# A change to a kernel

A Trainium2 kernel in raw Bass. Each change is traced through the code before it is run; then its result is given, and at the end why.

## The inputs

From the reference program:

~~~python
kernel_name = 'mk_prb_d2_jaxref_r4_c51c51'
~~~

The reference program's inputs, by name, type and shape:

~~~text
L0_attn_x: float32 [4, 2048, 256]
L0_attn_causal_mask: bool [1, 1, 512, 512]
L0_attn_W_qkv: float32 [256, 768]
L0_attn_W_out: float32 [256, 256]
L0_ffn_weight: float32 [256, 256]
L0_ffn_alpha: float32 [1]
L0_ffn_bias: float32 [256]
L1_attn_Wq: float32 [256, 256]
L1_attn_bq: float32 [256]
L1_attn_Wk: float32 [256, 64]
L1_attn_bk: float32 [64]
L1_attn_Wv: float32 [256, 64]
L1_attn_bv: float32 [64]
L1_attn_Wo: float32 [256, 256]
L1_attn_bo: float32 [256]
L1_ffn_gate_w: float32 [256, 8]
L1_ffn_Wu: float32 [8, 256, 64]
L1_ffn_Wv: float32 [8, 256, 64]
L1_ffn_Wo: float32 [8, 64, 256]
~~~

## The kernel

This version passes the check below. Parts that the changes do not touch are left out, as marked.

~~~python
from contextlib import ExitStack
import concourse.bass as bass
from concourse import mybir
F32 = mybir.dt.float32
BF16 = mybir.dt.bfloat16
U32 = mybir.dt.uint32
ALU = mybir.AluOpType
ACT = mybir.ActivationFunctionType
AX_X = mybir.AxisListType.X
P = 128
B, S, D = 4, 2048, 256
H, HD = 16, 16
KV = 4
G = H // KV
E, R = 8, 64
ER = E * R
C = D // P
TILES = S // P
W = 2
PAIRS = TILES // W
QB = 512
QT = S // QB
RB = QB // P
KC = S // P
UNITS = QT * KV * G
SUBS = KC * G
PARTS = 6
ROWS = PARTS * HD
MROW = ROWS
HB = 32
# ... lines 31 to 37 stand in the diff
    with ctx:
        def sb(name, shape, dt=F32):
            return ctx.enter_context(nc.sbuf_tensor(name, shape, dt))
        def sem(name):
# ... lines 42 to 55 stand in the diff
        eps_ln = sb("eps_ln", [P, 1])
# ... lines 57 to 63 stand in the diff
        tsum = sb("tsum", [P, 1])
        delta = sb("delta", [P, 2])
        ident = sb("ident", [P, P])
# ... lines 67 to 73 stand in the diff
        v1 = sb("v1", [P, KC, KV, HB])
        xres = sb("xres", [P, TILES, D])
        def per_tile(name, shape, dt=F32):
            return [sb(f"{name}{j}", shape, dt) for j in range(W)]
        xin = per_tile("xin", [P, D])
        x1 = per_tile("x1", [P, D])
# ... lines 80 to 86 left out
        phiqx = per_tile("phiqx", [P, 8 * P])
        am = per_tile("am", [P, H * P])
        vaug = per_tile("vaug", [P, H, HB])
        state = [sb(f"state{j}", [P, C * 8 * HB]) for j in range(W)]
        osb = per_tile("osb", [P, KV * P])
        xn2T = per_tile("xn2T", [P, C, P])
        qkv = per_tile("qkv", [P, QKV1 + E])
        top8 = per_tile("top8", [P, 8])
# ... lines 95 to 106 stand in the diff
        part = [[am[j][:].bitcast(BF16)[:, 6 * ER + i * NQK:6 * ER + (i + 1) * NQK] for i in range(3)] for j in range(W)]
        qtok = [phiqx[j][:].bitcast(BF16)[:, 0:H * ROWS].rearrange("p (h s d) -> p h s d", h=H, d=HD) for j in range(W)]
        ktok = [phiqx[j][:].bitcast(BF16)[:, H * ROWS:(H + KV) * ROWS].rearrange("p (h s d) -> p h s d", h=KV, d=HD)
# ... lines 110 to 135 stand in the diff
            return (rel // G) % KV, rel % G, qt + rel // BU
        def tile_numbers(eng, b, p):
            return [eng.snap(b * TILES + p * W + (j + 1)) for j in range(W)]
        block = ctx.enter_context(nc.Block())
        x_flat = x.rearrange("b s d -> (b s) d")
# ... lines 141 to 151 stand in the diff
                at += n
            at = 0
            for w, n in ((bq, D), (bk, KV * HD), (bv, KV * HD)):
                loads.append((bias1_row[:, at:at + n], w.partition_broadcast(P)))
                at += n
            for c in range(C):
                for w, dst in ((Wu, wu), (Wve, wve)):
                    loads.append((dst[:, c, :].rearrange("p (e r) -> p e r", e=E),
                                  w[:, c * P:(c + 1) * P, :].rearrange("e p r -> p e r")))
# ... lines 161 to 174 stand in the diff
                    for j in range(W):
                        sp.wait_ge(s["xb"], n[j])
                        sp.dma_start(xin[j][:], x_flat[bass.ds((n[j] - 1) * P, P), :]).then_inc(s_x_in[j], 16)
                with sp.Fori(0, QT) as qt:
                    for r in range(RB):
                        n = sp.snap(b * TILES + qt * RB + (r + 1))
                        sp.wait_ge(s["y"], n + 1)
                        sp.dma_start(out_flat[bass.ds((n - 1) * P, P), :], ytile[r % W][:]).then_inc(s_st_out[r % W], 16)
            for j in range(W):
                sp.wait_ge(s_st_out[j], 16 * (B * TILES // W + 1))
# ... lines 185 to 193 stand in the diff
            g.memset(ones[:], 1.0).then_inc(s["filled"], 1)
            g.memset(ident[:], 0.0).then_inc(s["filled"], 1)
# ... lines 196 to 202 stand in the diff
            for i in range(2):
# ... lines 204 to 210 stand in the diff
            g.affine_select(out=causal[:], in_=causal[:], compare_op=ALU.is_ge, fill=0.0, base=0,
# ... lines 212 to 219 stand in the diff
            pool.wait_ge(s["const"], 8)
            g.affine_select(out=head_rows[:], in_=head_rows[:], compare_op=ALU.is_ge, fill=0.0, base=HD - 1,
                            pattern=[[HD, 8]], channel_multiplier=-1).then_inc(s["const"], 1)
            pool.wait_ge(s["const"], CONSTS)
            pool.wait_ge(s["w_all"], 16 * LOADS)
            with pool.Fori(0, B) as b:
                g.memset(state[0][:], 0.0).then_inc(s["state"], 1)
                with pool.Fori(0, PAIRS) as p:
# ... lines 228 to 248 left out
                    g.tensor_tensor(state[1][:], state[0][:], osb[0][:], ALU.add).then_inc(s["state"], 1)
                    pool.wait_ge(s["state"], n[0] + (b + 1))
                    pool.wait_ge(s["um"], n[1])
                    pool.wait_ge(s["ot_ps"], n[0])
                    g.tensor_tensor(state[0][:], state[1][:], osb[1][:], ALU.add).then_inc(s["state"], 1)
                    for j in range(W):
                        pool.wait_ge(s["mv2"], n[j])
                        g.tensor_tensor(rstd[j][:], mv[j][:, 1:2], eps_ln[:], ALU.add).then_inc(s["veps2"], 1)
# ... lines 257 to 262 stand in the diff
                        q1 = part[j][1][:, 0:D].rearrange("p (h d) -> p h d", d=HD)
                        k = [part[j][i][:, D:NQK].rearrange("p (h d) -> p h d", d=HD) for i in range(3)]
                        for slot in (3, 4):
                            g.tensor_scalar(qtok[j][:, :, slot, :], q1, 1.0, None, ALU.mult).then_inc(s["qtok_p"], 1)
                        for slot, i in ((0, 0), (3, 0), (5, 0), (1, 1), (4, 1)):
# ... lines 268 to 275 left out
                    for j in range(W):
                        pool.wait_ge(s["sv"], n[j])
                        pool.wait_ge(s["gw"], n[j])
                        sv = su[j].rearrange("p (e r) -> p e r", e=E)
                        g.tensor_tensor(sv, sv, g1[j][:].unsqueeze(2).broadcast_to([P, E, R]), ALU.mult).then_inc(s["sg"], 1)
# ... lines 281 to 284 left out
                    g.tensor_tensor(mtok[i][:, :, 0:1], mmax[i][:].unsqueeze(2), minus_one[:].unsqueeze(2), ALU.mult).then_inc(s["m1"], 1)
# ... lines 286 to 289 left out
                    g.tensor_tensor(mtok[i][:, :, 1:2], mrest[:].unsqueeze(2), minus_one[:].unsqueeze(2), ALU.mult).then_inc(s["m2"], 1)
# ... lines 291 to 301 left out
        def _(act):
# ... lines 303 to 307 left out
            with act.Fori(0, B) as b:
                with act.Fori(0, PAIRS) as p:
# ... lines 310 to 327 left out
                    for j in range(W):
                        act.wait_ge(s["phikT_ps"], n[j])
                        a.activation(phikT[j], bk_(j, 0)[:, 0:D].rearrange("p (c q) -> p c q", c=C), ACT.Copy
                                     ).then_inc(s["phikT"], 1)
                    for j in range(W):
                        act.wait_ge(s["ot_ps"], n[j])
# ... lines 334 to 345 stand in the diff
                                     part[j][0][:, 0:D].rearrange("p (h d) -> p h d", d=HD).unsqueeze(2).broadcast_to([P, H, 3, HD]),
                                     ACT.Copy)
                        act.wait_ge(s["part2"], n[j])
                        a.activation(qtok[j][:, :, 5, :], part[j][2][:, 0:D].rearrange("p (h d) -> p h d", d=HD), ACT.Copy
                                     ).then_inc(s["qtok_a"], 1)
                    for j in range(W):
                        act.wait_ge(s["dv"], n[j])
                        a.activation(gt[j][:, 1:2], gt[j][:, 0:1], ACT.Exp).then_inc(s["edv"], 1)
                    for j in range(W):
                        act.wait_ge(s["sT_ps"], n[j])
                        a.activation(sT[j], bk_(j, 3).rearrange("p (c q) -> p c q", q=P), ACT.Copy).then_inc(s["sT"], 1)
# ... lines 357 to 389 stand in the diff
            raw = am[0][:, 0:C * D]
            mag = am[1][:, 0:C * D]
            a_gt = am[0][:, C * D:2 * C * D]
            tern = am[1][:, C * D:2 * C * D]
            dve.wait_ge(s["w_small"], 32)
            v.scalar_tensor_tensor(out=mag, in0=raw, scalar=-1.0, in1=raw, op0=ALU.mult, op1=ALU.max).then_inc(s["abs_set"], 1)
# ... lines 396 to 398 left out
            v.tensor_scalar(delta[:, 0:1], bk_(0, 1)[:, 0:1], 1.0 / (D * D), 0.7, ALU.mult, ALU.mult).then_inc(s["delta_set"], 1)
            dve.wait_ge(s["delta_set"], 1)
            v.tensor_scalar(delta[:, 1:2], delta[:, 0:1], -1.0, None, ALU.mult).then_inc(s["ndelta"], 1)
            v.tensor_scalar(a_gt, raw, delta[:, 0:1], None, ALU.is_gt).then_inc(s["above"], 1)
            dve.wait_ge(s["ndelta"], 1)
            dve.wait_ge(s["above"], 1)
            v.scalar_tensor_tensor(out=tern, in0=raw, scalar=delta[:, 1:2], in1=a_gt, op0=ALU.is_lt, op1=ALU.subtract,
                                   reverse1=True).then_inc(s["above"], 1)
            dve.wait_ge(s["above"], 2)
            v.tensor_scalar(tern, tern, alpha_col[:], None, ALU.mult).then_inc(s["above"], 1)
            v.memset(kaug[MROW:P, :, :], 0.0).then_inc(s["k_rows"], 1)
# ... lines 410 to 418 stand in the diff
            v.memset(spare[:, 3:4], 0.0).then_inc(s["mx"], MX_RING)
            v.memset(spare[:, 4:5], 0.0).then_inc(s["m2"], UNIT_RING)
            v.memset(spare[:, 5:6], 0.0).then_inc(s["mT_ps"], UNIT_RING)
            v.memset(spare[:, 8:9], 0.0).then_inc(s["mT"], 1)
# ... lines 423 to 429 stand in the diff
            def norm(j, n, src, k):
                sfx = "" if k == 1 else "2"
                return sfx
            with dve.Fori(0, B) as b:
                with dve.Fori(0, PAIRS) as p:
# ... lines 435 to 468 left out
                    for half in range(C):
                        for j in range(W):
                            for q in (2 * half, 2 * half + 1):
                                dve.wait_ge(s["at_ps"], (n[0] - 1) * 4 + (half * 2 * W + 2 * j + q % 2 + 1))
                                v.tensor_tensor(am3[j][:, 4 * q:4 * q + 4, :],
                                                bk_(j, (1, 2, 0, 3)[q]).rearrange("p (h q) -> p h q", h=4),
# ... lines 475 to 484 stand in the diff
                        v.tensor_tensor(x1[j][:], x1[j][:], bk_(j, 0)[:, 0:D], ALU.add).then_inc(s["x1"], 1)
                    layer_norm(x1, "st2", "mv2", "rstd2", "xn2", lambda j: dve.wait_ge(s["x1"], n[j]))
                    for j in range(W):
                        dve.wait_ge(s["prj_ps"], n[j])
                        v.tensor_tensor(qkv[j][:], bk_(j, 2)[:, 0:QKV1 + E], bias1_row[:], ALU.add).then_inc(s["qkv"], 1)
# ... lines 490 to 503 left out
                    for j in range(W):
                        v.tensor_tensor(gt[j][:, 0:1], top8[j][:, 1:2], top8[j][:, 0:1], ALU.subtract).then_inc(s["dv"], 1)
                    for j in range(W):
                        dve.wait_ge(s["part1"], n[j])
                        v.tensor_tensor(part[j][2], qkv[j][:, 0:NQK], part[j][1], ALU.subtract).then_inc(s["part2"], 1)
                    for j in range(W):
# ... lines 510 to 527 stand in the diff
                        v.tensor_tensor(su[j], su[j], bk_(j, 0), ALU.mult).then_inc(s["sv"], 1)
                    for j in range(W):
                        dve.wait_ge(s["gsum"], n[j])
                        v.reciprocal(gt[j][:, 3:4], gt[j][:, 2:3]).then_inc(s["w1st"], 1)
                    for j in range(W):
# ... lines 533 to 545 left out
                        v.tensor_tensor(g1[j][:], g1[j][:], g2[j][:], ALU.add).then_inc(s["gw"], 1)
# ... lines 547 to 552 left out
                                      bk_(j, 2).bitcast(BF16).rearrange("p (h q) -> p h q", h=8)[0:ROWS]).then_inc(s["qb"], 1)
                    for j in range(W):
                        dve.wait_ge(s["kt_ps"], n[j])
                        v.tensor_copy(kaug[0:ROWS, :, bass.ds(tok[j], P)],
                                      bk_(j, 1).bitcast(BF16)[0:ROWS, 0:KV * P].rearrange("p (h q) -> p h q", h=KV)
# ... lines 558 to 563 stand in the diff
                    dve.wait_ge(s["mx_ps"], first + (k + 1))
                    v.reduce_max(mx[i][:, k // 4, k % 4:k % 4 + 1], bank[MX_BANK[k % MX_RING]][:], AX_X).then_inc(s["mx"], 1)
                def unit_maximum(unit, first, i):
                    dve.wait_ge(s["mx"], first + (16 + MX_RING))
# ... lines 568 to 609 stand in the diff
            mm = t.matmul
            pe.wait_ge(s["const"], CONSTS)
            pe.wait_ge(s["sum_set"], 1)
            mm(bk_(0, 1)[:, 0:1], ones[:], tsum[:], start=True, stop=True).then_inc(s["total_ps"], 1)
            pe.wait_ge(s["above"], 3)
            for c in range(C):
                for o in range(C):
                    last = t.transpose(bk_(0, 0)[:, c * D + o * P:c * D + (o + 1) * P],
# ... lines 618 to 622 left out
            with pe.Fori(0, B) as b:
                with pe.Fori(0, PAIRS) as p:
# ... lines 625 to 659 left out
                    for j in range(W):
# ... lines 661 to 664 left out
                               start=g == 0, stop=False, skip_group_check=True)
                        for g in range(KV):
                            for h in range(G):
                                last = mm(bk_(j, 1)[HB * h:HB * (h + 1), g * P:(g + 1) * P], vaug[j][:, G * g + h, :],
                                          am3[j][:, G * g + h, :], start=False, stop=True, skip_group_check=True)
# ... lines 670 to 683 stand in the diff
                        for c in range(C):
                            last = t.transpose(bk_(j, 1)[:, c * P:(c + 1) * P], xn[j][:, c * P:(c + 1) * P], ident[:])
                        last.then_inc(s["xn2T_ps"], 1)
                    for j in range(W):
                        pe.wait_ge(s["xn2T"], n[j])
                        for c in range(C):
                            last = mm(bk_(j, 2)[:, 0:QKV1 + E], xn2T[j][:, c, :], w1[:, c, :], start=c == 0, stop=c == C - 1)
                        last.then_inc(s["prj_ps"], 1)
                    for j in range(W):
                        for w, dst, sm in ((wu, 3, "u_ps"), (wve, 0, "ve_ps")):
                            for c in range(C):
                                last = mm(bk_(j, dst), xn2T[j][:, c, :], w[:, c, :], start=c == 0, stop=c == C - 1)
                            last.then_inc(s[sm], 1)
                    def to_rows(j, bank_, tok, heads):
                        dst = bk_(j, bank_).bitcast(BF16)
                        for i, h in enumerate(heads):
                            last = t.transpose(dst[0:ROWS, i * P:(i + 1) * P], tok[j][:, h, 0:PARTS, :].rearrange("p s d -> p (s d)"),
# ... lines 701 to 712 left out
                    for j in range(W):
                        pe.wait_ge(s["sg"], n[j])
                        for c in range(ER // P):
                            last = t.transpose(bk_(j, 3)[:, c * P:(c + 1) * P], su[j][:, c * P:(c + 1) * P], ident[:])
                        last.then_inc(s["sT_ps"], 1)
                    for j in range(W):
                        pe.wait_ge(s["sT"], n[j])
                        for c in range(ER // P):
                            last = mm(bk_(j, 0)[:, 0:D], sT[j][:, c, :], woe[:, c, :], start=c == 0, stop=c == ER // P - 1)
                        last.then_inc(s["y1_ps"], 1)
                def maxima(first, gg, h, qt, k):
# ... lines 724 to 745 stand in the diff
                            last = mm(bank[O_BANK][HB * h:HB * (h + 1), :], v1[:, kc, g, :], probs[(G * kc + h) % (2 * G)],
                                      start=kc == 0, stop=kc == KC - 1, skip_group_check=True)
                        last.then_inc(s["av"], 1)
# ... lines 749 to 786 stand in the diff
                    first = pe.snap((b * UNITS + rel) * 16)
# ... lines 788 to 797 stand in the diff
        "L1_ffn_gate_w", "L1_ffn_Wu", "L1_ffn_Wv", "L1_ffn_Wo"]
def kernel(**inputs):
    import numpy as _np
    import concourse.bacc as _bacc
# ... lines 802 to 805 left out
    for name in _INS:
        a = _np.ascontiguousarray(inputs[name])
        arrays[f"in_{name}_dram"] = a
        args.append(nc.dram_tensor(f"in_{name}_dram", a.shape, _mybir.dt.from_np(a.dtype), kind="ExternalInput").ap())
    args.append(nc.dram_tensor("out_0_dram", (B, S, D), _mybir.dt.float32, kind="ExternalOutput").ap())
# ... lines 811 to 813 left out
~~~

## The check

Each version is built for the chip and then run in the instruction-level simulator with its race detector on. The run must end, and the outputs must be finite and agree with the reference within bounds. A version can fail by a data race, a semaphore race, a deadlock, NaN or inf, wrong values, a read of memory that it has not written, or a refusal by the build. The simulator fills memory that was never written with NaN and refuses most reads of bytes that still belong to an earlier tile.

## Change 1, to the kernel above

~~~diff
--- before.py
+++ after.py
@@ -31,7 +31,7 @@
 QKV1 = D + 2 * KV * HD
 EPS_LN = 1e-5
 EPS_DEN = 1e-6
-LOADS = 23
+LOADS = 17
 CONSTS = 9
 def two_layers(nc, x, W_qkv, W_out, W_tern, alpha, bias0, Wq, bq, Wk, bk, Wv, bv, Wo, bo, gate_w, Wu, Wve, Woe, out):
     ctx = ExitStack()
@@ -42,14 +42,15 @@
             return ctx.enter_context(nc.semaphore(name))
         bank = [ctx.enter_context(nc.psum_tensor(f"bank{i}", [P, 512], F32)) for i in range(8)]
         wqkv = sb("wqkv", [P, C, 3 * D])
-        wout0 = sb("wout0", [P, KV, D])
+        wout0 = sb("wout0", [P, C, D])
         tern_t = sb("tern_t", [P, C, D])
         w1 = sb("w1", [P, C, QKV1 + E])
         wu = sb("wu", [P, C, ER])
         wve = sb("wve", [P, C, ER])
-        wout1 = sb("wout1", [P, KV, D])
+        wout1 = sb("wout1", [P, C, D])
         woe = sb("woe", [P, ER // P, D])
         bias0_row = sb("bias0_row", [P, D])
+        bo_row = sb("bo_row", [P, D])
         bias1_row = sb("bias1_row", [P, QKV1 + E])
         minus_half = sb("minus_half", [P, 1])
         minus_one = sb("minus_one", [P, RB])
@@ -57,7 +58,6 @@
         carry = sb("carry", [P, 2 * W])
         carry_v = sb("carry_v", [P, 1])
         spare = sb("spare", [P, 13])
-        eps_sum = sb("eps_sum", [P, 1])
         eps_rows = sb("eps_rows", [P, 1])
         alpha_col = sb("alpha_col", [P, 1])
         ones = sb("ones", [P, P])
@@ -67,7 +67,7 @@
         ident_b = sb("ident_b", [P, P], BF16)
         causal = sb("causal", [P, P])
         head_rows = sb("head_rows", [P, 8])
-        den_pick = sb("den_pick", [P, G, HB])
+        eps_pick = sb("eps_pick", [P, G])
         expert_no = sb("expert_no", [P, E])
         qaug = sb("qaug", [P, H, S], BF16)
         kaug = sb("kaug", [P, KV, S], BF16)
@@ -95,12 +95,15 @@
         top8i = per_tile("top8i", [P, 8], U32)
         top8f = per_tile("top8f", [P, 8])
         gt = per_tile("gt", [P, 8])
+        rden = per_tile("rden", [P, H])
         g1 = per_tile("g1", [P, E])
         g2 = per_tile("g2", [P, E])
         phikT = [xn[j][:].rearrange("p (c q) -> p c q", c=C) for j in range(W)]
         phiqx3 = [phiqx[j][:].rearrange("p (h q) -> p h q", h=8) for j in range(W)]
         am3 = [am[j][:].rearrange("p (h q) -> p h q", h=H) for j in range(W)]
         eu = [am[j][:, 0:ER] for j in range(W)]
+        on0 = [am[j][:, 0:D].rearrange("p (h d) -> p h d", d=HD) for j in range(W)]
+        on0T = [osb[j][:, 0:D].rearrange("p (c q) -> p c q", c=C) for j in range(W)]
         su = [am[j][:, ER:2 * ER] for j in range(W)]
         sT = [am[j][:, 2 * ER:3 * ER].rearrange("p (c q) -> p c q", q=P) for j in range(W)]
         NQK = D + KV * HD
@@ -110,26 +113,29 @@
                 for j in range(W)]
         probs = [(phiqx[0], phiqx[1], am[1])[min(i // 2, 2)][:, (i % 2 if i < 4 else i - 4) * QB:(i % 2 + 1 if i < 4 else i - 3) * QB]
                  for i in range(2 * G)]
-        on1 = am[0][:].rearrange("p (g q) -> p g q", g=KV)
+        on1 = am[0][:, 0:RB * D].rearrange("p (r n) -> p r n", r=RB)
+        on1T = am[0][:, RB * D:2 * RB * D].rearrange("p (r c q) -> p r c q", r=RB, c=C)
         osb1 = osb[0][:]
+        rden1 = sb("rden_1", [P, RB, G])
         ytile = xn
         mx = [sb(f"mx{i}", [P, RB, 4]) for i in range(2)]
         mmax = [sb(f"mmax{i}", [P, RB]) for i in range(2)]
         mrest = sb("mrest", [P, RB])
         mtok = [sb(f"mtok{i}", [P, RB, HB], BF16) for i in range(2)]
-        names = """w_small w_all pads filled const total_ps abs_set sum_set delta_set ndelta above tern tern_ps k_rows eps_sum eps_rows
+        names = """w_small w_all filled const total_ps abs_set sum_set delta_set ndelta above tern tern_ps k_rows eps_rows
         xb st mv veps veps2 rstd xn xnT_ps xnT q_ps kv_ps negq negk expq expk vaug phiq phik phikT_ps phikT
-        phiqx u0_ps um state at_ps am ot_ps osb den_ps on y0_ps x1 st2 mv2 rstd2 xn2 xn2T_ps xn2T prj_ps u_ps ve_ps
+        phiqx u0_ps um state at_ps am ot_ps osb den_ps rden on onT_ps onT y0_ps x1 st2 mv2 rstd2 xn2 xn2T_ps xn2T prj_ps u_ps ve_ps
         qkv part0 rest part1 part2 qtok_a qtok_p ktok v1 qa_ps qb_ps qa qb kt_ps kt topv topi topf dv edv gsum w1st w2nd
-        g1 g2 gw eu eu1 sigm rden rden1 su sv sg sT_ps sT y1_ps xres
-        mx_ps mx mmax m1 mrest m2 mT_ps mT s_ps probs av osb1 den1_ps on1 y_ps y""".split()
+        g1 g2 gw tu su sv x1b sg sT_ps sT y1_ps xres
+        mx_ps mx mmax m1 mrest m2 mT_ps mT s_ps probs av osb1 out_ps rden1 on1 turn_ps turn y_ps y""".split()
         s = {n: sem("s_" + n) for n in names}
         s_x_in = [sem(f"s_x_in{j}") for j in range(W)]
         s_st_out = [sem(f"s_st_out{j}") for j in range(W)]
         def bk_(j, i):
             return bank[4 * j + i][:]
-        S_BANK, MX_BANK, O_BANK, MT_BANK, DEN_BANK = (0, 1, 2, 3), (4, 5), 6, 7, 7
-        PROBS_RING, S_RING, MX_RING, UNIT_RING = 2, G, 2, 2
+        S_BANK, MX_BANK, O_BANK, MISC_BANK = (0, 1), (2, 3, 4, 5), 6, 7
+        OUT_AT, TURN_AT, PROJ_AT, SHIFT_AT = 1, (3, 4), (7, 8, 9, 11), (2, 6, 10, 14)
+        PROBS_RING, S_RING, MX_RING, UNIT_RING = 2, 2, 4, 2
         LEAD = G + 1
         BU = KV * G
         def unit_at(rel, qt):
@@ -141,11 +147,12 @@
         out_flat = out.rearrange("b s d -> (b s) d")
         @block.sync
         def _(sp):
-            n_small = 0
             for dst, src in ((am[0][:, 0:C * D].rearrange("p (c n) -> p c n", c=C), W_tern.rearrange("(c p) n -> p c n", p=P)),
                              (alpha_col[:], alpha.partition_broadcast(P))):
                 sp.dma_start(dst, src).then_inc(s["w_small"], 16)
-            loads = [(wqkv[:], W_qkv.rearrange("(c p) n -> p c n", p=P)), (bias0_row[:], bias0.partition_broadcast(P))]
+            loads = [(wqkv[:], W_qkv.rearrange("(c p) n -> p c n", p=P)), (bias0_row[:], bias0.partition_broadcast(P)),
+                     (bo_row[:], bo.partition_broadcast(P)), (wout0[:], W_out.rearrange("(c p) n -> p c n", p=P)),
+                     (wout1[:], Wo.rearrange("(c p) n -> p c n", p=P))]
             at = 0
             for w, n in ((Wq, D), (Wk, KV * HD), (Wv, KV * HD), (gate_w, E)):
                 loads.append((w1[:, :, at:at + n], w.rearrange("(c p) n -> p c n", p=P)))
@@ -161,14 +168,7 @@
             loads.append((woe[:], Woe.rearrange("e r n -> (e r) n").rearrange("(c p) n -> p c n", p=P)))
             for dst, src in loads:
                 sp.dma_start(dst, src).then_inc(s["w_all"], 16)
-            sp.wait_ge(s["pads"], 1)
-            padded = [(dst[HB * j:HB * j + HD, :, :], w.rearrange(order, j=G, d=HD)[j])
-                      for j in range(G) for w, dst, order in ((W_out, wout0, "(g j d) n -> j d g n"),
-                                                              (Wo, wout1, "(j g d) n -> j d g n"))]
-            padded.append((wout1[HD:HD + 1, 0, :], bo.rearrange("(a n) -> a n", a=1)))
-            for dst, src in padded:
-                sp.dma_start(dst, src).then_inc(s["w_all"], 16)
-            assert len(loads) + len(padded) == LOADS
+            assert len(loads) == LOADS
             with sp.Fori(0, B) as b:
                 with sp.Fori(0, PAIRS) as p:
                     n = tile_numbers(sp, b, p)
@@ -185,9 +185,7 @@
         @block.gpsimd
         def _(pool):
             g = nc.gpsimd
-            g.memset(wout0[:], 0.0)
-            g.memset(wout1[:], 0.0)
-            g.memset(bias1_row[:, QKV1:QKV1 + E], 0.0).then_inc(s["pads"], 1)
+            g.memset(bias1_row[:, QKV1:QKV1 + E], 0.0).then_inc(s["filled"], 1)
             g.memset(minus_half[:], -0.5).then_inc(s["filled"], 1)
             g.memset(minus_one[:], -1.0).then_inc(s["filled"], 1)
             g.memset(eps_ln[:], EPS_LN).then_inc(s["filled"], 1)
@@ -196,7 +194,7 @@
             g.memset(ident_b[:], 0.0).then_inc(s["filled"], 1)
             g.memset(causal[:], 1.0).then_inc(s["filled"], 1)
             g.memset(head_rows[:], 1.0).then_inc(s["filled"], 1)
-            g.memset(den_pick[:], 0.0).then_inc(s["filled"], 1)
+            g.memset(eps_pick[:], 0.0).then_inc(s["filled"], 1)
             for j in range(W):
                 g.memset(vaug[j][:], 0.0).then_inc(s["filled"], 1)
             g.memset(v1[:], 0.0).then_inc(s["filled"], 1)
@@ -204,7 +202,7 @@
                 g.memset(mtok[i][:], 0.0).then_inc(s["filled"], 1)
             g.iota(expert_no[:], pattern=[[1, E]], base=0, channel_multiplier=0,
                    allow_small_or_imprecise_dtypes=True).then_inc(s["filled"], 1)
-            pool.wait_ge(s["filled"], 15)
+            pool.wait_ge(s["filled"], 16)
             for t in (ident, ident_b):
                 g.affine_select(out=t[:], in_=t[:], compare_op=ALU.not_equal, fill=1.0, base=0,
                                 pattern=[[-1, P]], channel_multiplier=1).then_inc(s["const"], 1)
@@ -212,8 +210,8 @@
                             pattern=[[1, P]], channel_multiplier=-1).then_inc(s["const"], 1)
             g.affine_select(out=head_rows[:], in_=head_rows[:], compare_op=ALU.is_ge, fill=0.0, base=0,
                             pattern=[[-HD, 8]], channel_multiplier=1).then_inc(s["const"], 1)
-            g.affine_select(out=den_pick[:], in_=den_pick[:], compare_op=ALU.not_equal, fill=1.0, base=-HD,
-                            pattern=[[-HB, G], [0, HB]], channel_multiplier=1).then_inc(s["const"], 1)
+            g.affine_select(out=eps_pick[:], in_=eps_pick[:], compare_op=ALU.not_equal, fill=EPS_DEN, base=-HD,
+                            pattern=[[-HB, G]], channel_multiplier=1).then_inc(s["const"], 1)
             for j in range(W):
                 g.memset(vaug[j][:, :, HD:HD + 1], 1.0).then_inc(s["const"], 1)
             g.memset(v1[:, :, :, HD:HD + 1], 1.0).then_inc(s["const"], 1)
@@ -257,6 +255,9 @@
                     for j in range(W):
                         pool.wait_ge(s["veps2"], n[j])
                         g.tensor_tensor(rstd[j][:], rstd[j][:], minus_half[:], ALU.pow).then_inc(s["rstd2"], 1)
+                    for j in range(W):
+                        pool.wait_ge(s["xn2"], n[j])
+                        g.tensor_tensor(x1[j][:], x1[j][:], bo_row[:], ALU.add).then_inc(s["x1b"], 1)
                     for j in range(W):
                         pool.wait_ge(s["part1"], n[j])
                         g.tensor_tensor(carry[:, 2 * j:2 * j + 1], minus_half[:], minus_half[:], ALU.mult)
@@ -334,12 +335,16 @@
                         act.wait_ge(s["state"], n[j] + (b + 1))
                         a.activation(osb[j][:], bk_(j, 1), ACT.Identity, bias=eps_rows[:]).then_inc(s["osb"], 1)
                     for j in range(W):
+                        act.wait_ge(s["onT_ps"], n[j])
+                        a.activation(on0T[j], bk_(j, 1)[:, 0:D].rearrange("p (c q) -> p c q", c=C), ACT.Copy
+                                     ).then_inc(s["onT"], 1)
+                    for j in range(W):
                         act.wait_ge(s["xn2T_ps"], n[j])
                         a.activation(xn2T[j][:], bk_(j, 1)[:, 0:D].rearrange("p (c q) -> p c q", c=C), ACT.Copy
                                      ).then_inc(s["xn2T"], 1)
                     for j in range(W):
                         act.wait_ge(s["u_ps"], n[j])
-                        a.activation(eu[j], bk_(j, 3), ACT.Exp, scale=-1.0).then_inc(s["eu"], 1)
+                        a.activation(eu[j], bk_(j, 3), ACT.Tanh, scale=0.5).then_inc(s["tu"], 1)
                     for j in range(W):
                         act.wait_ge(s["part0"], n[j])
                         a.activation(qtok[j][:, :, 0:3, :],
@@ -357,33 +362,42 @@
                 def shift_rows(unit, g, h, qt):
                     act.wait_ge(s["mT_ps"], unit + (1 + UNIT_RING))
                     a.activation(qaug[MROW:P, G * g + h, bass.ds(qt * QB, QB)],
-                                 bank[MT_BANK][MROW:P, 0:QB // 2].bitcast(BF16), ACT.Copy).then_inc(s["mT"], 1)
-                def block_act(qt, last):
-                    ubase = act.snap((b * QT + qt) * BU)
+                                 bank[MISC_BANK][MROW:P, 0:QB // 2].bitcast(BF16), ACT.Copy).then_inc(s["mT"], 1)
+                def turn(blk, half):
+                    act.wait_ge(s["turn_ps"], blk * 2 + (half + 1))
+                    a.activation(on1T[:, 2 * half:2 * half + 2, :, :],
+                                 bank[MISC_BANK][:].rearrange("p (r c q) -> p r c q", r=2, c=C), ACT.Copy).then_inc(s["turn"], 1)
+                def block_act(qt, first_block, last_block):
+                    blk = act.snap(b * QT + qt)
+                    ubase = act.snap(blk * BU)
                     for g in range(KV):
-                        grp = act.snap((b * QT + qt) * KV + g)
+                        grp = act.snap(blk * KV + g)
                         first = act.snap(grp * SUBS)
                         chunk0 = act.snap(grp * KC)
-                        for i in range(SUBS):
-                            if i % G == 0:
-                                act.wait_ge(s["av"], chunk0 + (i // G + 1))
-                            act.wait_ge(s["s_ps"], first + (i + 1))
-                            a.activation(probs[i % (2 * G)], bank[S_BANK[i % G]][:], ACT.Exp, scale=HD ** -0.5
-                                         ).then_inc(s["probs"], 1)
-                            if i % 16 == 10:
-                                rel = G * g + G + i // 16
-                                if not (last and rel >= BU):
-                                    shift_rows(ubase + rel, *unit_at(rel, qt))
+                        for kc in range(KC):
+                            act.wait_ge(s["av"], chunk0 + (kc + 1))
+                            for h in range(G):
+                                i = G * kc + h
+                                act.wait_ge(s["s_ps"], first + (i + 1))
+                                a.activation(probs[i % (2 * G)], bank[S_BANK[i % S_RING]][:], ACT.Exp, scale=HD ** -0.5
+                                             ).then_inc(s["probs"], 1)
+                            rel = G * g + G + kc // 4
+                            if kc in SHIFT_AT and not (last_block and rel >= BU):
+                                shift_rows(ubase + rel, *unit_at(rel, qt))
+                            if kc in TURN_AT and g == 0 and not first_block:
+                                turn(blk - 1, TURN_AT.index(kc))
                         act.wait_ge(s["av"], chunk0 + (KC + PROBS_RING))
-                        if g > 0:
-                            act.wait_ge(s["den1_ps"], grp)
-                        act.wait_ge(s["on1"], grp + 1)
+                        if g > 0 or not first_block:
+                            act.wait_ge(s["out_ps"], grp)
                         a.activation(osb1, bank[O_BANK][:], ACT.Copy).then_inc(s["osb1"], 1)
                 for rel in range(LEAD - 1):
                     shift_rows(b * UNITS + rel, *unit_at(rel, 0))
-                with act.Fori(0, QT - 1) as qt:
-                    block_act(qt, False)
-                block_act(QT - 1, True)
+                block_act(0, True, False)
+                with act.Fori(1, QT - 1) as qt:
+                    block_act(qt, False, False)
+                block_act(QT - 1, False, True)
+                for half in range(2):
+                    turn(b * QT + (QT - 1), half)
         @block.vector
         def _(dve):
             v = nc.vector
@@ -410,9 +424,7 @@
             dve.wait_ge(s["k_rows"], 1)
             v.memset(kaug[MROW:MROW + 2, :, :], 1.0).then_inc(s["k_rows"], 1)
             dve.wait_ge(s["const"], CONSTS)
-            v.reduce_sum(eps_sum[:], den_pick[:].rearrange("p g e -> p (g e)"), AX_X).then_inc(s["eps_sum"], 1)
-            dve.wait_ge(s["eps_sum"], 1)
-            v.tensor_scalar(eps_rows[:], eps_sum[:], EPS_DEN / HB, None, ALU.mult).then_inc(s["eps_rows"], 1)
+            v.reduce_sum(eps_rows[:], eps_pick[:], AX_X).then_inc(s["eps_rows"], 1)
             v.memset(spare[:, 0:1], 0.0).then_inc(s["xb"], W)
             v.memset(spare[:, 1:2], 0.0).then_inc(s["probs"], S_RING)
             v.memset(spare[:, 2:3], 0.0).then_inc(s["av"], PROBS_RING)
@@ -423,7 +435,6 @@
             v.memset(spare[:, 9:10], 0.0).then_inc(s["osb1"], 1)
             v.memset(spare[:, 10:11], 0.0).then_inc(s["on1"], 1)
             v.memset(spare[:, 11:12], 0.0).then_inc(s["y"], 1)
-            v.memset(spare[:, 12:13], 0.0).then_inc(s["rden1"], 1)
             for j in range(W):
                 v.memset(spare[:, 6 + j:7 + j], 0.0).then_inc(s_st_out[j], 16)
             dve.wait_ge(s["w_all"], 16 * LOADS)
@@ -475,10 +486,12 @@
                                                 causal[:].unsqueeze(1).broadcast_to([P, 4, P]), ALU.mult).then_inc(s["am"], 1)
                     for j in range(W):
                         dve.wait_ge(s["den_ps"], n[j])
-                        v.reciprocal(eu[j], bk_(j, 2)).then_inc(s["rden"], 1)
+                        o = bk_(j, 2).rearrange("p (h e) -> p h e", e=HB)
+                        v.reciprocal(rden[j][:].unsqueeze(2), o[:, :, HD:HD + 1]).then_inc(s["rden"], 1)
                     for j in range(W):
                         dve.wait_ge(s["rden"], n[j])
-                        v.tensor_tensor(osb[j][:], osb[j][:], eu[j], ALU.mult).then_inc(s["on"], 1)
+                        v.tensor_tensor(on0[j], bk_(j, 2).rearrange("p (h e) -> p h e", e=HB)[:, :, 0:HD],
+                                        rden[j][:].unsqueeze(2).broadcast_to([P, H, HD]), ALU.mult).then_inc(s["on"], 1)
                     for j in range(W):
                         dve.wait_ge(s["y0_ps"], n[j])
                         dve.wait_ge(s["xb"], n[j] + W)
@@ -510,18 +523,12 @@
                         dve.wait_ge(s["topi"], n[j])
                         v.tensor_copy(top8f[j][:], top8i[j][:]).then_inc(s["topf"], 1)
                     for j in range(W):
-                        dve.wait_ge(s["eu"], n[j])
-                        dve.wait_ge(s["u_ps"], n[j])
-                        v.tensor_scalar(eu[j], eu[j], 1.0, None, ALU.add).then_inc(s["eu1"], 1)
-                    for j in range(W):
-                        dve.wait_ge(s["eu1"], n[j])
-                        v.reciprocal(eu[j], eu[j]).then_inc(s["sigm"], 1)
-                    for j in range(W):
-                        dve.wait_ge(s["sigm"], n[j])
-                        v.tensor_tensor(su[j], bk_(j, 3), eu[j], ALU.mult).then_inc(s["su"], 1)
+                        dve.wait_ge(s["tu"], n[j])
+                        v.scalar_tensor_tensor(out=su[j], in0=eu[j], scalar=1.0, in1=bk_(j, 3), op0=ALU.add, op1=ALU.mult
+                                               ).then_inc(s["su"], 1)
                     for j in range(W):
                         dve.wait_ge(s["edv"], n[j])
-                        v.tensor_scalar(gt[j][:, 2:3], gt[j][:, 1:2], 1.0, None, ALU.add).then_inc(s["gsum"], 1)
+                        v.tensor_scalar(gt[j][:, 2:3], gt[j][:, 1:2], 1.0, 2.0, ALU.add, ALU.mult).then_inc(s["gsum"], 1)
                     for j in range(W):
                         dve.wait_ge(s["ve_ps"], n[j])
                         dve.wait_ge(s["su"], n[j])
@@ -558,6 +565,7 @@
                                       ).then_inc(s["kt"], 1)
                     for j in range(W):
                         dve.wait_ge(s["y1_ps"], n[j])
+                        dve.wait_ge(s["x1b"], n[j])
                         v.tensor_tensor(xres[:, bass.ds(p * W + j, 1), :], x1[j][:].unsqueeze(1),
                                         bk_(j, 0)[:, 0:D].unsqueeze(1), ALU.add).then_inc(s["xres"], 1)
                 def maxima(first, i, k):
@@ -568,42 +576,46 @@
                     dve.wait_ge(s["m2"], unit + 1)
                     v.reduce_max(mmax[i][:], mx[i][:], AX_X).then_inc(s["mmax"], 1)
                 def normalize(grp, g):
-                    dve.wait_ge(s["den1_ps"], grp + 1)
-                    v.reciprocal(on1[:, g, :], bank[DEN_BANK][:]).then_inc(s["rden1"], 1)
-                    dve.wait_ge(s["rden1"], grp + 2)
-                    v.tensor_tensor(on1[:, g, :], osb1, on1[:, g, :], ALU.mult).then_inc(s["on1"], 1)
-                def block_dve(qt, last):
+                    o = bank[MISC_BANK][:].rearrange("p (r h e) -> p r h e", r=RB, h=G)
+                    dve.wait_ge(s["out_ps"], grp + 1)
+                    v.reciprocal(rden1[:].unsqueeze(3), o[:, :, :, HD:HD + 1]).then_inc(s["rden1"], 1)
+                    dve.wait_ge(s["rden1"], grp + 1)
+                    v.tensor_tensor(on1.rearrange("p r (h g d) -> p r h g d", h=G, g=KV)[:, :, :, g, :], o[:, :, :, 0:HD],
+                                    rden1[:].unsqueeze(3).broadcast_to([P, RB, G, HD]), ALU.mult).then_inc(s["on1"], 1)
+                def projected(qt, r):
+                    dve.wait_ge(s["y_ps"], b * TILES + qt * RB + (r + 1))
+                    dve.wait_ge(s_st_out[r % W], (b * (TILES // W) + qt * (RB // W) + (r // W + 1)) * 16)
+                    v.tensor_tensor(ytile[r % W][:].unsqueeze(1), xres[:, bass.ds(qt * RB + r, 1), :],
+                                    bank[MISC_BANK][:, 0:D].unsqueeze(1), ALU.add).then_inc(s["y"], 1)
+                def block_dve(qt, first_block, last_block):
                     base = dve.snap((b * QT + qt) * BU)
                     grp = dve.snap((b * QT + qt) * KV)
                     for g in range(KV):
-                        for k in range(G):
-                            rel = G * g + LEAD + k
-                            valid = not (last and rel >= BU)
-                            if valid:
-                                first = dve.snap((base + rel) * 16)
-                                for kk in range(8):
-                                    maxima(first, rel % 2, kk)
-                            if k == 0 and g > 0:
-                                normalize(grp + (g - 1), g - 1)
-                            if valid:
-                                for kk in range(8, 16):
-                                    maxima(first, rel % 2, kk)
-                                unit_maximum(base + rel, first, rel % 2)
-                    normalize(grp + (KV - 1), KV - 1)
-                    for r in range(RB):
-                        t = b * TILES + qt * RB + r
-                        dve.wait_ge(s["y_ps"], t + 1)
-                        dve.wait_ge(s_st_out[r % W], (b * (TILES // W) + qt * (RB // W) + (r // W + 1)) * 16)
-                        v.tensor_tensor(ytile[r % W][:].unsqueeze(1), xres[:, bass.ds(qt * RB + r, 1), :],
-                                        bank[S_BANK[r]][:, 0:D].unsqueeze(1), ALU.add).then_inc(s["y"], 1)
+                        for kc in range(KC):
+                            rel = G * g + LEAD + kc // 4
+                            if not (last_block and rel >= BU):
+                                if kc % 4 == 0:
+                                    first = dve.snap((base + rel) * 16)
+                                for k in range(4 * (kc % 4), 4 * (kc % 4) + 4):
+                                    maxima(first, rel % 2, k)
+                                if kc % 4 == 3:
+                                    unit_maximum(base + rel, first, rel % 2)
+                            if kc == OUT_AT and (g > 0 or not first_block):
+                                normalize(grp + (g - 1), (g - 1) % KV)
+                            if kc in PROJ_AT and g == 0 and not first_block:
+                                projected(qt - 1, PROJ_AT.index(kc))
                 for rel in range(LEAD):
                     first = dve.snap((b * UNITS + rel) * 16)
                     for kk in range(16):
                         maxima(first, rel % 2, kk)
                     unit_maximum(b * UNITS + rel, first, rel % 2)
-                with dve.Fori(0, QT - 1) as qt:
-                    block_dve(qt, False)
-                block_dve(QT - 1, True)
+                block_dve(0, True, False)
+                with dve.Fori(1, QT - 1) as qt:
+                    block_dve(qt, False, False)
+                block_dve(QT - 1, False, True)
+                normalize((b + 1) * (QT * KV) - 1, KV - 1)
+                for r in range(RB):
+                    projected(QT - 1, r)
         @block.tensor
         def _(pe):
             t = nc.tensor
@@ -670,14 +682,20 @@
                         last.then_inc(s["ot_ps"], 1)
                     for j in range(W):
                         pe.wait_ge(s["osb"], n[j])
-                        mm(bk_(j, 2), den_pick[:].rearrange("p g e -> p (g e)"), osb[j][:], start=True, stop=True
-                           ).then_inc(s["den_ps"], 1)
+                        for g in range(KV):
+                            last = t.transpose(bk_(j, 2)[:, g * P:(g + 1) * P], osb[j][:, g * P:(g + 1) * P], ident[:])
+                        last.then_inc(s["den_ps"], 1)
+                    for j in range(W):
+                        pe.wait_ge(s["on"], n[j])
+                        for c in range(C):
+                            last = t.transpose(bk_(j, 1)[:, c * P:(c + 1) * P], am[j][:, c * P:(c + 1) * P], ident[:])
+                        last.then_inc(s["onT_ps"], 1)
                     for j in range(W):
                         for c in range(C):
                             mm(bk_(j, 0)[:, 0:D], xnT[j][:, c, :], tern_t[:, c, :], start=c == 0, stop=False)
-                        pe.wait_ge(s["on"], n[j])
-                        for g in range(KV):
-                            last = mm(bk_(j, 0)[:, 0:D], osb[j][:, g * P:(g + 1) * P], wout0[:, g, :], start=False, stop=g == KV - 1)
+                        pe.wait_ge(s["onT"], n[j])
+                        for c in range(C):
+                            last = mm(bk_(j, 0)[:, 0:D], on0T[j][:, c, :], wout0[:, c, :], start=False, stop=c == C - 1)
                         last.then_inc(s["y0_ps"], 1)
                     for j in range(W):
                         pe.wait_ge(s["xn2"], n[j])
@@ -724,22 +742,40 @@
                     pe.wait_ge(s["mx"], first + (k + 1))
                     mm(bank[MX_BANK[k % MX_RING]][:], qaug[0:ROWS, G * gg + h, bass.ds(qt * QB + (k // 4) * P, P)],
                        kaug[0:ROWS, gg, (k % 4) * 512:(k % 4 + 1) * 512], start=True, stop=True).then_inc(s["mx_ps"], 1)
-                def shift_rows(unit, i, groups):
-                    pe.wait_ge(s["rden1"], groups + 1)
+                def shift_rows(unit, i):
                     pe.wait_ge(s["m2"], unit + (1 + UNIT_RING))
                     pe.wait_ge(s["mT"], unit + 1)
                     for r in range(RB):
-                        last = t.transpose(bank[MT_BANK][MROW:P, r * (P // 2):(r + 1) * (P // 2)].bitcast(BF16), mtok[i][:, r, :],
+                        last = t.transpose(bank[MISC_BANK][MROW:P, r * (P // 2):(r + 1) * (P // 2)].bitcast(BF16), mtok[i][:, r, :],
                                            ident_b[:])
                     last.then_inc(s["mT_ps"], 1)
-                def denominators(grp, units):
+                def to_queries(grp):
                     pe.wait_ge(s["osb1"], grp + 2)
+                    for r in range(RB):
+                        last = t.transpose(bank[MISC_BANK][:, r * P:(r + 1) * P], osb1[:, r * P:(r + 1) * P], ident[:])
+                    last.then_inc(s["out_ps"], 1)
+                def turn(blk, half, units):
+                    pe.wait_ge(s["on1"], (blk + 1) * KV + 1)
+                    if half == 0:
+                        pe.wait_ge(s["mT"], units + 1)
+                    else:
+                        pe.wait_ge(s["turn"], blk * 2 + 1)
+                    for r in range(2):
+                        for c in range(C):
+                            last = t.transpose(bank[MISC_BANK][:, (C * r + c) * P:(C * r + c + 1) * P],
+                                               on1[:, 2 * half + r, c * P:(c + 1) * P], ident[:])
+                    last.then_inc(s["turn_ps"], 1)
+                def project(blk, r, units):
+                    pe.wait_ge(s["turn"], blk * 2 + 2)
+                    pe.wait_ge(s["y"], blk * RB + (r + 1))
                     pe.wait_ge(s["mT"], units + 1)
-                    mm(bank[DEN_BANK][:], den_pick[:].rearrange("p g e -> p (g e)"), osb1, start=True, stop=True
-                       ).then_inc(s["den1_ps"], 1)
-                def block_pe(qt, last_block):
-                    base = pe.snap((b * QT + qt) * BU)
-                    grp0 = pe.snap((b * QT + qt) * KV)
+                    for c in range(C):
+                        last = mm(bank[MISC_BANK][:, 0:D], on1T[:, r, c, :], wout1[:, c, :], start=c == 0, stop=c == C - 1)
+                    last.then_inc(s["y_ps"], 1)
+                def block_pe(qt, first_block, last_block):
+                    blk = pe.snap(b * QT + qt)
+                    base = pe.snap(blk * BU)
+                    grp0 = pe.snap(blk * KV)
                     def weighted(first, g, kc):
                         pe.wait_ge(s["probs"], first + (G * (kc + 1) + S_RING))
                         for h in range(G):
@@ -749,38 +785,38 @@
                     for g in range(KV):
                         first = pe.snap((grp0 + g) * SUBS)
                         for kc in range(KC):
-                            if kc == 0 and g == 0:
-                                pe.wait_ge(s["y"], b * TILES + qt * RB + 1)
+                            rel = G * g + LEAD + kc // 4
+                            if kc % 4 == 0 and not (last_block and rel >= BU):
+                                mfirst = pe.snap((base + rel) * 16)
                             for h in range(G):
                                 i = G * kc + h
                                 if kc == 0:
                                     pe.wait_ge(s["mT"], base + (G * g + h + 2))
                                 pe.wait_ge(s["probs"], first + (i + 1))
-                                mm(bank[S_BANK[h]][:], kaug[:, g, kc * P:(kc + 1) * P],
+                                mm(bank[S_BANK[i % S_RING]][:], kaug[:, g, kc * P:(kc + 1) * P],
                                    qaug[:, G * g + h, bass.ds(qt * QB, QB)], start=True, stop=True).then_inc(s["s_ps"], 1)
-                                rel = G * g + LEAD + i // 16
                                 if not (last_block and rel >= BU):
-                                    if i % 16 == 0:
-                                        mfirst = pe.snap((base + rel) * 16)
                                     maxima(mfirst, *unit_at(rel, qt), i % 16)
                             if kc == 1:
                                 pe.wait_ge(s["osb1"], grp0 + (g + 1))
                             if kc >= 1:
                                 weighted(first, g, kc - 1)
-                            if kc % 4 == 2:
-                                rel = G * g + G + kc // 4
-                                if not (last_block and rel >= BU):
-                                    shift_rows(base + rel, rel % 2, grp0 + g)
-                            if kc == 1 and g > 0:
-                                denominators(grp0 + (g - 1), base + (G * g + G))
+                            if kc == OUT_AT and (g > 0 or not first_block):
+                                to_queries(grp0 + (g - 1))
+                            if kc in TURN_AT and g == 0 and not first_block:
+                                turn(blk - 1, TURN_AT.index(kc), base + (G + 1))
+                            if kc in PROJ_AT and g == 0 and not first_block:
+                                project(blk - 1, PROJ_AT.index(kc), base + (G + 2 if kc < 10 else G + 3))
+                            rel = G * g + G + kc // 4
+                            if kc in SHIFT_AT and not (last_block and rel >= BU):
+                                if kc == 2:
+                                    pe.wait_ge(s["on1"], grp0 + (g + 1))
+                                if kc == 6 and g == 0 and not first_block:
+                                    pe.wait_ge(s["turn"], blk * 2)
+                                if kc == 10 and g == 0 and not first_block:
+                                    pe.wait_ge(s["y"], blk * RB)
+                                shift_rows(base + rel, rel % 2)
                         weighted(first, g, KC - 1)
-                    denominators(grp0 + (KV - 1), base + (BU + G if not last_block else BU))
-                    pe.wait_ge(s["on1"], grp0 + (KV + 1))
-                    for r in range(RB):
-                        for g in range(KV):
-                            last = mm(bank[S_BANK[r]][:, 0:D], on1[:, g, r * P:(r + 1) * P], wout1[:, g, :],
-                                      start=g == 0, stop=g == KV - 1)
-                        last.then_inc(s["y_ps"], 1)
                 pe.wait_ge(s["xres"], (b + 1) * TILES)
                 pe.wait_ge(s["v1"], (b + 1) * TILES)
                 for rel in range(LEAD):
@@ -788,10 +824,16 @@
                     for k in range(16):
                         maxima(first, *unit_at(rel, 0), k)
                     if rel >= 1:
-                        shift_rows(b * UNITS + (rel - 1), (rel - 1) % 2, b * (QT * KV))
-                with pe.Fori(0, QT - 1) as qt:
-                    block_pe(qt, False)
-                block_pe(QT - 1, True)
+                        shift_rows(b * UNITS + (rel - 1), (rel - 1) % 2)
+                block_pe(0, True, False)
+                with pe.Fori(1, QT - 1) as qt:
+                    block_pe(qt, False, False)
+                block_pe(QT - 1, False, True)
+                to_queries((b + 1) * (QT * KV) - 1)
+                for half in range(2):
+                    turn(b * QT + (QT - 1), half, (b + 1) * UNITS)
+                for r in range(RB):
+                    project(b * QT + (QT - 1), r, (b + 1) * UNITS)
     return nc
 _INS = ["L0_attn_x", "L0_attn_W_qkv", "L0_attn_W_out", "L0_ffn_weight", "L0_ffn_alpha", "L0_ffn_bias",
         "L1_attn_Wq", "L1_attn_bq", "L1_attn_Wk", "L1_attn_bk", "L1_attn_Wv", "L1_attn_bv", "L1_attn_Wo", "L1_attn_bo",
~~~

### Trace

1. Hunks in order.
- LOADS 23→17. wout0/wout1 become [P,C,D]; bo_row, eps_pick, rden and rden1 are new; eps_sum and den_pick go.
- Views on0, on0T, on1 and on1T lie over am and osb. Semaphores rden, onT, tu, x1b, out_ps, turn and turn_ps are new or changed.
- Banks: S (0,1), MX (2,3,4,5), O 6, MISC 7. S_RING is 2, MX_RING 4.
- SP: the padded loads and `pads` go. Pool: `filled` waits 16, eps_pick is built, x1b is added.
- ACT: onT copy, Tanh, turn, new block order. DVE: normalisation in query layout, doubled gate sum, projected.
- PE: transposes replace the denominator matmuls; to_queries, turn and project all use bank 7.

2. Constants. Loads: 5+4+3+4+1 = 17, matching LOADS. Fills: bias1_row, minus_half, minus_one, eps_ln, ones, ident, ident_b, causal, head_rows, eps_pick, vaug×2, v1, mtok×2, iota = 16. `const`: 2+1+1+1+2+1, then the second head_rows, = 9. The bias1_row memset covers QKV1 onward and the bias loads end at QKV1, so they are disjoint. Closed.

3. eps_rows. The select puts EPS_DEN where p = 16+32g, and the row sum gives it at 16, 48, 80 and 112. Those are the denominator rows HB*h+HD. Same values as before.

4. Layer 0 values. The transpose puts query q on partitions, with column g*128+32h+d = 32(4g+h)+d. `o[:, :, HD:HD+1]` is the denominator. on0 columns are head*16+d, matching `W_out.rearrange("(c p) n -> p c n")`. Each DVE operation has a single PSUM input.

5. Layer 0 hazards. on0 overwrites am[j][:,0:256] after `den_ps`, which PE issues after the am3 matmuls. The PE transposes into bank (j,1) wait `on`, and ACT's read of that bank ended before `osb`. ACT writes on0T into osb after `onT_ps`, which follows PE's reads of osb. The projection waits `onT`, so xn2T_ps cannot overwrite bank (j,1) early. Tanh writes eu after `u_ps`, later on PE than the on0 reads. Closed.

6. x1b. Pool adds bo_row after `xn2`, whose producer has read x1, and the xres operation waits `x1b`. bo_row is loaded before Pool passes `w_all`. The bias enters once, replacing the ones-row trick. The body of layer_norm is left out, so its stages are known only by the waits.

7. SiLU. (tanh(u/2)+1)*u is twice silu. `gsum` is 2(1+e), so its reciprocal is half the first weight. The second weight's lines are left out; nothing printed contradicts e times that reciprocal. The removed DVE wait on `u_ps` is implied by `tu`, which follows `u_ps` on ACT.

8. Maxima ring. `mx` is seeded with 4. Writing k waits first+k+1, hence k-3 reads, so index k-4 has been read. Bank 2+k%4 is free. S ring: seed 2, wait first+i+1 means i-2 has been read. Weighted waits first+4(kc+1)+2, all of chunk kc. Closed.

9. Bank 7 in a middle block, g=0. Is each handover guarded?
- kc=1 to_queries: the last shift (next block's rel 3) was awaited at kc=0 by `mT` ≥ base+5.
- kc=2 shift: `on1` ≥ grp0+g+1, with seed 1, means normalize(grp0+g-1) is done.
- kc=3 turn: mT ≥ base+6 covers unit base+4. kc=4 waits the first turn copy. kc=6 waits `turn` ≥ 2*blk, both halves.
- kc=7,8,9 project: mT ≥ base+7, and `y` for the prior read. kc=10 waits `y` ≥ 4*blk; with the seed, r=0..2 have been read.
- kc=11 project: mT ≥ base+8.
- kc=14 shift has no `y` wait. The m2 it awaits comes from unit rel 7, whose maximum DVE issues before projected(3). However, PE at kc=13 issues maxima k=4..7 of rel 8, waiting for DVE reads k=0..3, which follow projected(3) on the DVE. The Trainium skill gives that queue as strict FIFO ("TensorE: Matmul & The Clock Gate"). Closed.

10. Data views. on1 columns (h g d) match Wo's old "(j g d)" order. on1 takes am[0] 0:1024 and on1T 1024:2048; probs uses am[1] and phiqx. ACT's turn writes follow `turn_ps`, which follows the prior block's project reads on PE. Closed.

11. Progress. ACT's order in an iteration is exp, shift (2), turn (3,4), and PE's matches. DVE normalizes at kc=1 after its maxima; PE issues its kc=1 maxima before to_queries. SP stores as `y` climbs, and projected waits on the matching earlier store. No cycle appears.

12. Last block, g=3, with b=0: blk=3, grp0=12, base=48. Here rel = 12+5+kc//4 ≥ 17, so there are no maxima. The shift rel is 16+kc//4 ≥ 16, so `if kc in SHIFT_AT and not (last_block and rel >= BU)` is false for every kc. The line inside it, `pe.wait_ge(s["on1"], grp0 + (g + 1))`, is therefore skipped. At kc=1 PE runs to_queries(14) into bank 7, and DVE runs normalize(14), reading bank 7 twice.

13. The next bank 7 write is `to_queries((b + 1) * (QT * KV) - 1)`, grp 15, with only `pe.wait_ge(s["osb1"], grp + 2)`. Does osb1 = 17 imply normalize(14) finished? ACT's fifteenth-index group copy waits `av`, then `out_ps` ≥ 15, which PE alone increments. The former `act.wait_ge(s["on1"], grp + 1)` is deleted. ACT's exps wait `av` and `s_ps`, both from PE. PE's waits after kc=1 in g=3 are `probs` and `osb1`, from ACT. `mT` was awaited at kc=0, before to_queries(14).

14. Could a DVE edge enter another way? The maxima ended at g=2, kc=11, and no m2 or `y` wait stands in g=3. DVE waits `out_ps` ≥ 16 for normalize(15), but that orders DVE after PE, not PE after DVE. The turn's `on1` ≥ 17 comes after the final to_queries. So PE's grp 15 transposes write all of bank 7 with nothing ordering them after DVE's reads for grp 14. In time some fourteen chunks separate them, so values would probably be right, but the ordering is missing in every batch. "PSUM — Partial Sum Buffer" in the Trainium skill requires semaphore guarding per bank and quadrant between engines.

15. Remaining: after the final project, the next batch's phase 1 needs bank 7 at (1,3). Its inputs come through DVE work issued after projected, which orders it as far as the printed lines show.

16. Weighing: the arithmetic, counts and other bank 7 handovers hold. The one fault found is the unguarded reuse of bank 7 at the tail of the last block, structural and first met in batch 0. Right values are likely if only timing mattered; a detector that follows semaphores should report DVE's read of bank 7 against PE's write. The forecast is a data race.

Verdict before the run: it fails with a data race (chance of passing: 27 in 100).

### Result

The version failed with a data race.

~~~text
PsumBankConflict: PSUM bank conflict (core 0): PE WRITE(bank7) and the earlier DVE READ(bank7) both use PSUM bank 7, partitions 0-31, and nothing orders them: the earlier instruction is DVE instruction #1760 and engine PE is only synchronized with DVE instructions through #1758.
Prior Instruction I-8847 : DVE TensorTensor wait:S[s_rden1]>=R[DVE_tmp_8842] out=[dt.float32@am0_set+32:[[2048, 128], [64, 16], [1, 16]]] in=[dt.float32@bank7_set:[[512, 128], [32, 16], [1, 16]], dt.float32@rden_1_set:[[16, 128], [1, 16], [0, 16]]] op=AluOpType.mult  update:S[s_on1]++1
Current Instruction I-17553 :  PE Matmult wait:S[s_osb1]>=R[PE_tmp_17550] out=[dt.float32@bank7_set:[[512, 128], [1, 128]]] in=[dt.float32@ident_set:[[128, 128], [1, 128]], dt.float32@osb0_set:[[512, 128], [1, 128]]] start_tensor_calc=True stop_tensor_calc=True is_transpose=True tile_size=(128, 128) tile_position=(0, 0) 
~~~

## Trying a fix

Steps 12 to 14 found this fault. DVE instruction #1760, `I-8847`, writes `am0_set+32`, so g=2: normalize(14). PE `I-17553` is the tail `to_queries`, waiting only for `s_osb1`. The repair must supply `on1` ≥ 1+15 before it; elsewhere kc=2 shifts already supply the equivalent wait.

~~~diff
--- before.py
+++ after.py
@@ -830,4 +830,5 @@
                     block_pe(qt, False, False)
                 block_pe(QT - 1, False, True)
+                pe.wait_ge(s["on1"], (b + 1) * (QT * KV))
                 to_queries((b + 1) * (QT * KV) - 1)
                 for half in range(2):
~~~

With seed 1 and one increment per group, `on1` reaches (b+1)*16 exactly when the batch's second-last normalize has read bank 7. That normalize needs only the earlier `out_ps`, so the wait adds no cycle, and the last group's increment comes only after the tail transposes. The remaining risk is a fault that the first one hid, such as bank reuse or values at the batch boundary, where some lines are left out. Chance of passing: 83 in 100.

The patched version passed the check.

The run confirms that the tail wait cures the fault and that values and completion hold in the simulator; the patched version was not run on a chip. It gives up only the freedom of the tail transposes to start before normalize(14) ends. The forecast's "needs only the earlier `out_ps`" is false: the multiply also waits `rden1`, which DVE itself raises. The wait could instead stand inside `to_queries`, as `on1` ≥ grp + 1.

## Why change 1 failed

PE and DVE uses of one PSUM bank in the same 32-partition quadrant must be ordered, and here both cover all partitions; the rule comes from the message and from the Trainium skill's "PSUM — Partial Sum Buffer". Before the change, ACT's copy into `osb1` waited for `on1`, and PE's wait on that copy inherited the order.

On a chip, overlapping accesses raise PSUM_COLLISION, but about fourteen key chunks of PE and ACT work normally lie between them. Whether they would ever meet is not run.

The trace in hindsight. Steps 12 to 14 decided it, and they hold.

Recounts agree: 17 loads, 16 fills, 9 constants, `osb1` 17, `out_ps` 15, and maxima ending at g=2, kc=11.

Step 9's kc=14 doubt is closed by code: `mx` puts PE behind DVE reads issued after `projected(3)`. The patched version adds no `y` wait there and passes.

Steps 6, 7 and 15 rested partly on left-out lines; the patched version, with one added wait, settles values and completion in the simulator. The timing remark in step 14 is not run.

To carry over. When a change drops a cross-engine wait because another engine no longer reads that data, list each bank reuse the wait ordered indirectly. Check the last block too, where conditional work such as the row shifts drops out along with its waits.
